# Raw-Bass graph-attention layer with residual and layernorm: factored softmax weights, byte-packed mask transpose, blocked PE aggregation, hand-written semaphores on all engines

A Trainium2 kernel in raw Bass, reviewed for correctness before it was run.

## The reference

~~~python
import numpy as np
import jax
import jax.numpy as jnp
def _softmax(x, axis=-1):
    return jax.nn.softmax(x, axis=axis)
def _gelu(x):
    return jax.nn.gelu(x, approximate=True)
def _silu(x):
    return jax.nn.silu(x)
def _sigmoid(x):
    return jax.nn.sigmoid(x)
def _layernorm(x, axis=-1, eps=1e-05):
    m = jnp.mean(x, axis=axis, keepdims=True)
    v = jnp.var(x, axis=axis, keepdims=True)
    return (x - m) / jnp.sqrt(v + eps)
def _scatter_add(tgt, idx, src, axis=0):
    return tgt.at[idx].add(src)
def _segment_sum(src, seg, n):
    return jax.ops.segment_sum(src, seg, n)
kernel_name = 'mk_adj_resnorm_d1_adj_r2_415a81'
def setup_inputs(seed: int=0):
    np.random.seed(seed)
    _w = jnp.asarray
    def _rec_inputs():
        import jax
        import jax.numpy as jnp
        _gk = jax.random.key(seed)
        x = 0.0002279 + 0.9999 * jax.random.normal(jax.random.fold_in(_gk, 1), (4096, 128), jnp.float32)
        _a = jax.random.bernoulli(jax.random.fold_in(_gk, 2), 0.00195312, (4096, 4096))
        _a = jnp.logical_or(_a, jnp.swapaxes(_a, -1, -2))
        _a = jnp.logical_or(_a, jnp.eye(4096, dtype=bool))
        adj = _a.astype(jnp.int32)
        return (x, adj)
    x, adj = _rec_inputs()
    def _L0_gnn_setup():
        import jax, jax.numpy as jnp
        import numpy as np
        N, D = (4096, 128)
        key = jax.random.key(seed)
        k1, k2, k3 = jax.random.split(key, 3)
        adj = jax.random.randint(k1, (N, N), 0, 2, dtype=jnp.int32)
        emb = jax.random.normal(k2, (N, D), dtype=jnp.float32)
        attn = jax.random.normal(k3, (2 * D, 1), dtype=jnp.float32)
        return {'adj': adj, 'emb': emb, 'attn': attn}
    _L0_gnn_all = _L0_gnn_setup()
    _L0_gnn_in = {k: v for k, v in _L0_gnn_all.items() if k in ('attn',)}
    del _L0_gnn_all
    return {'x': x, 'adj': adj, 'L0_gnn_attn': _L0_gnn_in['attn']}
def reference(x, adj, L0_gnn_attn):
    import jax
    import jax.numpy as jnp
    def _L0_gnn_ref(adj, emb, attn):
        import jax, jax.numpy as jnp
        import numpy as np
        N, D = (4096, 128)
        d = emb.shape[1]
        s_i = emb @ attn[:d]
        s_j = emb @ attn[d:]
        e = jax.nn.leaky_relu(s_i + s_j.T, negative_slope=0.2)
        neg_inf = jnp.float32(-1000000000.0)
        e = e + jnp.where(adj > 0, jnp.float32(0.0), neg_inf)
        alpha = jax.nn.softmax(e, axis=1)
        return alpha @ emb
    x = _layernorm(x + _L0_gnn_ref(adj, x, L0_gnn_attn), axis=-1)
    return x
_drawn_inputs = setup_inputs
def setup_inputs(seed=0):
    import zlib
    import numpy as np
    out = dict(_drawn_inputs(seed))
    spreads = {}
    factors = {}
    for name, (base, spread) in spreads.items():
        noise = np.random.default_rng([zlib.crc32(name.encode()), seed]).standard_normal(out[name].shape)
        drawn = base * np.exp(spread * noise) if base else spread * noise
        out[name] = jnp.asarray(drawn.astype(out[name].dtype))
    for name, factor in factors.items():
        out[name] = (out[name] * factor).astype(out[name].dtype)
    return out
~~~

## The kernel

A first version; none has passed the check yet.

The kernel computes attention over a 4096-node graph, adds the residual and normalises each row, without forming the logits. It factors exp(leaky_relu(s_i+s_j)) into a per-row term, `d_j` and `max(q_i, r_j)`, so that one Vector instruction per chunk yields unnormalised weights. ScalarE turns the int32 adjacency into bytes, and VectorE transposes four bytes at a time as 32-bit words, matching the interleaved `xj` node order. The PE accumulates numerator and denominator together in one bank per row tile, over blocks that grow from one to eight tiles, while the previous block is normalised and stored.

~~~python
import concourse.bass as bass
from concourse import mybir
from contextlib import ExitStack
def gat_kernel(nc: bass.Bass, x: bass.AP, adj: bass.AP, attn: bass.AP, out: bass.AP):
    fp32 = mybir.dt.float32
    i32 = mybir.dt.int32
    u8 = mybir.dt.uint8
    u32 = mybir.dt.uint32
    ALU = mybir.AluOpType
    ACT = mybir.ActivationFunctionType
    X = mybir.AxisListType.X
    P = 128
    N, D = x.shape
    TILES = N // P
    Q = 4
    QC = N // Q
    B = 32
    K = 4
    FB = QC // (B * K)
    CHUNKS = FB * K
    D1 = D + 1
    PITCH = D + 2
    BLOCKS = [1, 1, 2, 4, 8, 8, 8]
    FIRST = [sum(BLOCKS[:s]) for s in range(len(BLOCKS))]
    MAXT = max(BLOCKS)
    NB = len(BLOCKS)
    ADJ_SLOTS = 4
    BYTE_SLOTS = 2
    W_SLOTS = K
    SLOPE = 0.2
    EPS = 1e-5
    BANK = 512
    RB = N // BANK
    adj_v = adj.rearrange("(t g a) (q c) -> t q a g c", g=P // B, a=B, q=Q)
    xj_v = x.rearrange("(pb fb b k) d -> pb b fb k d", pb=Q, fb=FB, b=B)
    xi_v = x.rearrange("(t p) d -> p t d", p=P)
    out_v = out.rearrange("(t p) d -> p t d", p=P)
    with ExitStack() as ctx:
        def sb(name, shape, dt):
            return ctx.enter_context(nc.sbuf_tensor(name, shape, dt))
        def sem(name):
            return ctx.enter_context(nc.semaphore(name))
        adj_in = sb("adj_in", [P, ADJ_SLOTS, P // B, QC], i32)
        mask_bytes = sb("mask_bytes", [P, BYTE_SLOTS, P // B, QC], u8)
        mask_t = sb("mask_t", [P, 2, FB, MAXT * P, K], u8)
        weights = sb("weights", [P, W_SLOTS, MAXT * P], fp32)
        xj = sb("xj", [P, CHUNKS, PITCH], fp32)
        q_row = sb("q_row", [P, N], fp32)
        agg = sb("agg", [P, MAXT, PITCH], fp32)
        y = sb("y", [P, MAXT, D], fp32)
        attn_i = sb("attn_i", [P, 1], fp32)
        attn_iw = sb("attn_iw", [P, P], fp32)
        attn_j = sb("attn_j", [P, D], fp32)
        ident = sb("ident", [P, P], fp32)
        ones = sb("ones", [P, P], fp32)
        s_j = sb("s_j", [P, CHUNKS], fp32)
        r_j = sb("r_j", [P, CHUNKS], fp32)
        d_j = sb("d_j", [P, CHUNKS], fp32)
        smax = sb("smax", [P, 2], fp32)
        shift = sb("shift", [P, 2], fp32)
        rden = sb("rden", [P, MAXT], fp32)
        total = sb("total", [P, MAXT], fp32)
        neg_mean = sb("neg_mean", [P, MAXT], fp32)
        square_sum = sb("square_sum", [P, MAXT], fp32)
        variance = sb("variance", [P, MAXT], fp32)
        half = sb("half", [P, MAXT], fp32)
        rstd = sb("rstd", [P, MAXT], fp32)
        offset = sb("offset", [P, MAXT], fp32)
        sig_bias = sb("sig_bias", [P, 1], fp32)
        spare = mask_t[:, 1, :, :, :].rearrange("p f i k -> p (f i k)").bitcast(fp32)
        xT = spare[:, 0:N]
        prod = spare[:, N:2 * N]
        banks = [ctx.enter_context(nc.psum_tensor(f"bank{i}", [P, BANK], fp32)) for i in range(8)]
        x_loaded = sem("x_loaded")
        attn_loaded = sem("attn_loaded")
        xi_loaded = sem("xi_loaded")
        adj_loaded = [sem(f"adj_loaded{i}") for i in range(ADJ_SLOTS)]
        out_stored = sem("out_stored")
        ident_zeroed = sem("ident_zeroed")
        consts_ready = sem("consts_ready")
        attn_wide = sem("attn_wide")
        xT_in_psum = sem("xT_in_psum")
        xT_ready = sem("xT_ready")
        s_i_in_psum = sem("s_i_in_psum")
        products_ready = sem("products_ready")
        s_j_ready = sem("s_j_ready")
        row_max_ready = sem("row_max_ready")
        max_turned = sem("max_turned")
        max_found = sem("max_found")
        max_spread = sem("max_spread")
        shift_ready = sem("shift_ready")
        factors_ready = sem("factors_ready")
        q_exp_ready = sem("q_exp_ready")
        q_ready = sem("q_ready")
        xj_scaled = sem("xj_scaled")
        bytes_ready = sem("bytes_ready")
        mask_ready = sem("mask_ready")
        weights_ready = sem("weights_ready")
        weights_used = sem("weights_used")
        tile_summed = sem("tile_summed")
        tile_copied = sem("tile_copied")
        rden_ready = sem("rden_ready")
        y_ready = sem("y_ready")
        total_ready = sem("total_ready")
        mean_ready = sem("mean_ready")
        squares_ready = sem("squares_ready")
        variance_ready = sem("variance_ready")
        rstd_ready = sem("rstd_ready")
        offset_ready = sem("offset_ready")
        out_ready = sem("out_ready")
        block = ctx.enter_context(nc.Block())
        @block.sync
        def _(sp):
            for pb in range(Q):
                for fb in range(FB):
                    sp.dma_start(xj[B * pb:B * (pb + 1), fb * K:(fb + 1) * K, 0:D],
                                 xj_v[pb, :, fb, :, :]).then_inc(x_loaded, 16)
            sp.dma_start(attn_i[:], attn[0:D, :]).then_inc(attn_loaded, 16)
            sp.dma_start(attn_j[:], attn[D:2 * D, :].rearrange("d o -> o d").broadcast_to([P, D])).then_inc(attn_loaded, 16)
            def load_tile(t, slot):
                for q in range(Q):
                    sp.dma_start(adj_in[B * q:B * (q + 1), slot, :, :],
                                 adj_v[bass.ds(t, 1), q, :, :, :].rearrange("o a g c -> (o a) g c")
                                 ).then_inc(adj_loaded[slot], 16)
            for t in range(ADJ_SLOTS):
                load_tile(t, t)
            with sp.Fori(1, TILES // ADJ_SLOTS) as turn:
                for slot in range(ADJ_SLOTS):
                    sp.wait_ge(bytes_ready, (turn - 1) * ADJ_SLOTS + (slot + 1))
                    load_tile(turn * ADJ_SLOTS + slot, slot)
        @block.gpsimd
        def _(pool):
            nc.gpsimd.memset(ident[:], 0.0).then_inc(ident_zeroed, 1)
            nc.gpsimd.memset(ones[:], 1.0)
            nc.gpsimd.memset(half[:], -0.5)
            nc.gpsimd.memset(sig_bias[:], -100.0)
            pool.wait_ge(ident_zeroed, 1)
            nc.gpsimd.affine_select(out=ident[:], in_=ident[:], compare_op=ALU.not_equal, fill=1.0, base=0,
                                    pattern=[[-1, P]], channel_multiplier=1).then_inc(consts_ready, 1)
            nc.gpsimd.dma_start(y[:, 0:BLOCKS[0], :], xi_v[:, 0:BLOCKS[0], :]).then_inc(xi_loaded, 16)
            for s in range(NB):
                n = BLOCKS[s]
                pool.wait_ge(total_ready, s + 1)
                nc.gpsimd.tensor_scalar(neg_mean[:, 0:n], total[:, 0:n], -1.0 / D, 0.0,
                                        ALU.mult, ALU.add).then_inc(mean_ready, 1)
                pool.wait_ge(squares_ready, s + 1)
                nc.gpsimd.tensor_scalar(variance[:, 0:n], square_sum[:, 0:n], 1.0 / D, EPS,
                                        ALU.mult, ALU.add).then_inc(variance_ready, 1)
                pool.wait_ge(variance_ready, s + 1)
                nc.gpsimd.tensor_tensor(rstd[:, 0:n], variance[:, 0:n], half[:, 0:n], ALU.pow).then_inc(rstd_ready, 1)
                pool.wait_ge(rstd_ready, s + 1)
                nc.gpsimd.tensor_tensor(offset[:, 0:n], neg_mean[:, 0:n], rstd[:, 0:n],
                                        ALU.mult).then_inc(offset_ready, 1)
                if s + 1 < NB:
                    pool.wait_ge(out_stored, 16 * (s + 1))
                    nc.gpsimd.dma_start(y[:, 0:BLOCKS[s + 1], :],
                                        xi_v[:, FIRST[s + 1]:FIRST[s + 1] + BLOCKS[s + 1], :]).then_inc(xi_loaded, 16)
        @block.scalar
        def _(act):
            xT_v = xT.rearrange("d (pb fb b k) -> d fb k pb b", pb=Q, fb=FB, b=B)
            for fb in range(FB):
                act.wait_ge(xT_in_psum, fb + 1)
                for k in range(K):
                    last = nc.scalar.copy(xT_v[:, fb, k, :, :],
                                   banks[fb % 4][:, k * P:(k + 1) * P].rearrange("d (pb b) -> d pb b", pb=Q))
                last.then_inc(xT_ready, 1)
            act.wait_ge(shift_ready, 1)
            nc.scalar.activation(r_j[:], s_j[:], ACT.Exp, bias=shift[:, 0:1], scale=1 - SLOPE)
            nc.scalar.activation(d_j[:], s_j[:], ACT.Exp, bias=shift[:, 1:2], scale=SLOPE).then_inc(factors_ready, 1)
            nc.scalar.activation(xj[:, :, D], s_j[:], ACT.Exp, bias=shift[:, 1:2], scale=SLOPE)
            for rb in range(RB):
                act.wait_ge(s_i_in_psum, rb + 1)
                nc.scalar.activation(q_row[:, rb * BANK:(rb + 1) * BANK], banks[rb % (RB - 1)][:, :], ACT.Exp,
                                     bias=shift[:, 0:1], scale=SLOPE - 1).then_inc(q_exp_ready, 1)
            def to_bytes(t):
                act.wait_ge(adj_loaded[t % ADJ_SLOTS], 16 * Q * (t // ADJ_SLOTS + 1))
                if t >= BYTE_SLOTS:
                    act.wait_ge(mask_ready, t - BYTE_SLOTS + 1)
                nc.scalar.activation(mask_bytes[:, t % BYTE_SLOTS, :, :], adj_in[:, t % ADJ_SLOTS, :, :],
                                     ACT.Sigmoid, bias=sig_bias[:], scale=200.0).then_inc(bytes_ready, 1)
            def copy_sums(s):
                n, t0 = BLOCKS[s], FIRST[s]
                if s >= 1:
                    act.wait_ge(y_ready, s)
                for t in range(n):
                    if t < n - 1:
                        act.wait_ge(tile_summed, t0 - s + t + 1)
                    else:
                        act.wait_ge(weights_used, (s + 1) * CHUNKS)
                    nc.scalar.copy(agg[:, t, 0:D1], banks[t][:, 0:D1]).then_inc(tile_copied, 1)
            def finish(s):
                n, t0 = BLOCKS[s], FIRST[s]
                act.wait_ge(y_ready, s + 1)
                for t in range(n):
                    last = nc.scalar.activation(agg[:, t, 0:D], y[:, t, :], ACT.Identity, accum_out=total[:, t:t + 1])
                last.then_inc(total_ready, 1)
                act.wait_ge(mean_ready, s + 1)
                for t in range(n):
                    last = nc.scalar.activation(agg[:, t, 0:D], y[:, t, :], ACT.Square, bias=neg_mean[:, t:t + 1],
                                                accum_out=square_sum[:, t:t + 1])
                last.then_inc(squares_ready, 1)
                act.wait_ge(offset_ready, s + 1)
                for t in range(n):
                    last = nc.scalar.activation(y[:, t, :], y[:, t, :], ACT.Identity, bias=offset[:, t:t + 1],
                                                scale=rstd[:, t:t + 1])
                last.then_inc(out_ready, 1)
                act.wait_ge(out_ready, s + 1)
                act.dma_start(out_v[:, t0:t0 + n, :], y[:, 0:n, :]).then_inc(out_stored, 16)
            for t in range(FIRST[2]):
                to_bytes(t)
            for s in range(NB):
                copy_sums(s)
                ahead = range(FIRST[s + 2], FIRST[s + 2] + BLOCKS[s + 2]) if s + 2 < NB else []
                for t in ahead[:BYTE_SLOTS]:
                    to_bytes(t)
                finish(s)
                for t in ahead[BYTE_SLOTS:]:
                    to_bytes(t)
            act.wait_ge(out_stored, 16 * NB)
        @block.vector
        def _(dve):
            dve.wait_ge(attn_loaded, 32)
            dve.wait_ge(consts_ready, 1)
            nc.vector.tensor_scalar(attn_iw[:], ones[:], attn_i[:], None, ALU.mult).then_inc(attn_wide, 1)
            dve.wait_ge(x_loaded, 16 * Q * FB)
            nc.vector.tensor_tensor(prod.rearrange("p (c d) -> p c d", c=CHUNKS), xj[:, :, 0:D],
                                    attn_j[:].unsqueeze(1).broadcast_to([P, CHUNKS, D]),
                                    ALU.mult).then_inc(products_ready, 1)
            dve.wait_ge(products_ready, 1)
            nc.vector.reduce_sum(s_j[:], prod.rearrange("p (c d) -> p c d", c=CHUNKS), X).then_inc(s_j_ready, 1)
            dve.wait_ge(s_j_ready, 1)
            nc.vector.reduce_max(smax[:, 0:1], s_j[:], X).then_inc(row_max_ready, 1)
            dve.wait_ge(max_turned, 1)
            nc.vector.reduce_max(smax[0:1, 1:2], banks[7][0:1, 0:P], X).then_inc(max_found, 1)
            dve.wait_ge(max_spread, 1)
            nc.vector.tensor_scalar(shift[:, 0:1], banks[7][:, P:P + 1], SLOPE - 1, None, ALU.mult)
            nc.vector.tensor_scalar(shift[:, 1:2], banks[7][:, P:P + 1], -SLOPE, None, ALU.mult).then_inc(shift_ready, 1)
            dve.wait_ge(factors_ready, 1)
            nc.vector.tensor_tensor(xj[:, :, 0:D], xj[:, :, 0:D], d_j[:].unsqueeze(2).broadcast_to([P, CHUNKS, D]),
                                    ALU.mult).then_inc(xj_scaled, 1)
            dve.wait_ge(q_exp_ready, RB)
            nc.vector.tensor_scalar(q_row[:], q_row[:], 1.0, None, ALU.min).then_inc(q_ready, 1)
            def turn_mask(s, t):
                row = (t - FIRST[s]) * P
                dve.wait_ge(bytes_ready, t + 1)
                src = mask_bytes[:, t % BYTE_SLOTS, :, :].bitcast(u32).rearrange("p g (f w) -> p g f w", w=B)
                dst = mask_t[:, s % 2, :, :, :].rearrange("p f i k -> p f (i k)").bitcast(u32)
                nc.vector.transpose(dst[:, :, row:row + P].rearrange("p f (g a) -> p g f a", a=B),
                                    src).then_inc(mask_ready, 1)
            def finish(s):
                n, t0 = BLOCKS[s], FIRST[s]
                dve.wait_ge(tile_copied, t0 + n)
                nc.vector.reciprocal(rden[:, 0:n], agg[:, 0:n, D]).then_inc(rden_ready, 1)
                dve.wait_ge(rden_ready, s + 1)
                dve.wait_ge(xi_loaded, 16 * (s + 1))
                for t in range(n):
                    last = nc.vector.scalar_tensor_tensor(y[:, t, :], agg[:, t, 0:D], rden[:, t:t + 1],
                                                          y[:, t, :], ALU.mult, ALU.add)
                last.then_inc(y_ready, 1)
            dve.wait_ge(q_ready, 1)
            for t in range(BLOCKS[0]):
                turn_mask(0, t)
            for s in range(NB):
                n, t0 = BLOCKS[s], FIRST[s]
                dve.wait_ge(mask_ready, t0 + n)
                n_next = BLOCKS[s + 1] if s + 1 < NB else 0
                for f in range(FB):
                    for k in range(K):
                        c = f * K + k
                        g = s * CHUNKS + c
                        if g >= W_SLOTS:
                            dve.wait_ge(weights_used, g - W_SLOTS + 1)
                        nc.vector.scalar_tensor_tensor(
                            weights[:, k, 0:n * P], q_row[:, t0 * P:(t0 + n) * P], r_j[:, c:c + 1],
                            mask_t[:, s % 2, f, 0:n * P, k], ALU.max, ALU.mult).then_inc(weights_ready, 1)
                    if n_next >= FB // 2 and f % (FB // n_next) == FB // n_next - 1:
                        turn_mask(s + 1, FIRST[s + 1] + f // (FB // n_next))
                    if s >= 1 and f == 1:
                        finish(s - 1)
                if 0 < n_next < FB // 2:
                    for t in range(FIRST[s + 1], FIRST[s + 1] + n_next):
                        turn_mask(s + 1, t)
            finish(NB - 1)
        @block.tensor
        def _(pe):
            pe.wait_ge(consts_ready, 1)
            pe.wait_ge(x_loaded, 16 * Q * FB)
            for fb in range(FB):
                if fb >= 4:
                    pe.wait_ge(xT_ready, fb - 3)
                for k in range(K):
                    last = nc.tensor.transpose(banks[fb % 4][:, k * P:(k + 1) * P], xj[:, fb * K + k, 0:D], ident[:])
                last.then_inc(xT_in_psum, 1)
            pe.wait_ge(row_max_ready, 1)
            nc.tensor.transpose(banks[7][0:1, 0:P], smax[:, 0:1], ident[:]).then_inc(max_turned, 1)
            pe.wait_ge(max_found, 1)
            nc.tensor.matmul(banks[7][:, P:P + 1], ones[0:1, :], smax[0:1, 1:2], start=True, stop=True).then_inc(max_spread, 1)
            pe.wait_ge(attn_wide, 1)
            pe.wait_ge(xT_ready, FB)
            for rb in range(RB):
                if rb == RB - 1:
                    pe.wait_ge(q_exp_ready, 1)
                nc.tensor.matmul(banks[rb % (RB - 1)][:, :], attn_iw[:], xT[:, rb * BANK:(rb + 1) * BANK],
                                 start=True, stop=True).then_inc(s_i_in_psum, 1)
            pe.wait_ge(q_exp_ready, RB)
            pe.wait_ge(xj_scaled, 1)
            for s in range(NB):
                n, t0 = BLOCKS[s], FIRST[s]
                for c in range(CHUNKS):
                    pe.wait_ge(weights_ready, s * CHUNKS + c + 1)
                    for t in range(n):
                        if c == 0 and s >= 1 and t < BLOCKS[s - 1]:
                            pe.wait_ge(tile_copied, FIRST[s - 1] + t + 1)
                        last = nc.tensor.matmul(banks[t][:, 0:D1], weights[:, c % W_SLOTS, t * P:(t + 1) * P],
                                                xj[:, c, 0:D1], start=(c == 0), stop=(c == CHUNKS - 1))
                        if c == CHUNKS - 1 and t < n - 1:
                            last.then_inc(tile_summed, 1)
                    last.then_inc(weights_used, 1)
_INS = ['x', 'adj', 'L0_gnn_attn']
def kernel(**inputs):
    import numpy as _np
    import concourse.bacc as _bacc
    from concourse import mybir as _mybir
    from concourse.bass_utils import run_bass_kernel_spmd as _run
    nc = _bacc.Bacc("TRN2", target_bir_lowering=False, num_devices=1)
    arrays, args = {}, []
    for name in _INS:
        a = _np.ascontiguousarray(inputs[name])
        arrays[f"in_{name}_dram"] = a
        args.append(nc.dram_tensor(f"in_{name}_dram", a.shape, _mybir.dt.from_np(a.dtype), kind="ExternalInput").ap())
    args.append(nc.dram_tensor("out_0_dram", (4096, 128), _mybir.dt.float32, kind="ExternalOutput").ap())
    gat_kernel(nc, *args)
    r = _run(nc, [arrays], core_ids=[0])
    return r.results[0]["out_0_dram"]
~~~

## The check

The check is the build for the chip, then a run in the instruction-level simulator with its race detector on. The run must end, and the outputs must be finite and agree with the reference within bounds. The ways it can end:

A. it passes
B. a data race: two accesses to the same memory (SBUF, PSUM or DRAM) that nothing orders, a PSUM bank conflict among them
C. a semaphore race: a wait that different increments can meet, or an increment or clear that is not ordered with a wait and can change what the wait sees
D. deadlock or hang: instructions wait on each other for ever, whether the build finds the cycle, the simulator stops, or the run times out
E. NaN or inf turns up in an output or on the way
F. wrong values: finite, but they differ from the reference by more than the check allows
G. a read of memory that was never written or still holds another tile's data, or an access out of bounds
H. the build refuses the kernel: no space, an operand or instruction that the hardware rules do not allow, or a check of the builder such as low-precision accumulation
I. the chip stops the program with an error

## The review, before the run

**Layout.** A packed word at (f, w) holds columns `q*1024 + f*128 + w*4 + k`. After the 32x32 block transpose it sits on partition 32q+w at (f, row, k). `xj_v` puts node `pb*1024 + fb*128 + b*4 + k` on partition 32pb+b, chunk fb*4+k, so the two agree. `xT_v` restores natural order for `q_row`.

**Space.** SBUF comes to about 200,000 bytes per partition, under the roughly 208 KiB usable. The eight PSUM tensors fill the eight banks exactly.

**Setup aliases.** `xT` and `prod` live in mask slot 1, first overwritten by `turn_mask(1, 1)`. The PE's last read of `xT` precedes `q_exp_ready` 8, and DVE waits `q_exp_ready, RB` first. `xj` is scaled in place after `factors_ready`, which follows every xT copy and so every transpose. ACT's column D is disjoint from that write, and `q_exp_ready` covers it for the PE.

**PSUM.** Transposes reuse bank fb%4 after `xT_ready, fb - 3`. The eighth s_i matmul reuses bank 0 after `q_exp_ready, 1`. Bank 7 alternates PE and DVE through `max_turned`, `max_found` and `max_spread`. In the main loop each old bank waits `tile_copied, FIRST[s - 1] + t + 1`. BLOCKS never shrinks, so the other banks are idle. Each accumulation group owns its bank, so `start` clears nothing live.

**Weights.** DVE waits `weights_used, g - W_SLOTS + 1`, the release of chunk g-4, and c % 4 equals k. `tile_summed` gains n-1 per block, so the base `t0 - s` is right. The last tile uses `weights_used, (s + 1) * CHUNKS`.

**Masks and adjacency.** `to_bytes(t)` waits for the turn of tile t-2. SP reloads a slot after `bytes_ready` reaches the old tile plus one. Four DMAs share each `adj_loaded`, but ACT waits for the full 64 per round, and the next round starts only after that conversion. DVE overwrites mask slot s%2 in loop s+1 only after all block-s weights are used.

**Deadlock.** The tightest point is loop 3. Turns of tiles 8 and 9 precede `finish(2)`, and ACT converts both before its own `finish(2)`. Tile 10 is converted after ACT's finish, which of DVE needs only the finish at f == 1. Loops 4 and 5 repeat this. In loop 2, tiles 4 and 5 are converted before ACT's `finish(1)`, tiles 6 and 7 after it, and turns fall at f=1,3,5,7. The last loop has n_next = 0 and short-circuits before the division.

**Epilogue.** The `y` load waits `out_stored`, so one load or store is in flight per semaphore. `agg` scratch writes wait `y_ready`. Identity, Square and the final scale are separated by Pool round trips, which also order `neg_mean`, `variance` and `rstd`. `half` and `sig_bias` precede `consts_ready` in Pool order and reach their readers through the PE.

**Same-engine dependencies.** `products_ready`, `s_j_ready`, `q_ready`, `rden_ready`, `variance_ready` and `rstd_ready` each guard a read after write.

**Numerics.** exp(e) = exp(s_i)·d_j·max(exp(-0.8 s_i), exp(0.8 s_j)) up to constants. Clamping q at 1 matters only when q dominates every r, and then it cancels. With s near ±45, r is about 1e-30 at worst and q cannot overflow. Self-loops keep the denominator positive. Sigmoid(±100) gives bytes 1 and 0.

**Least trusted.** `nc.vector.transpose(dst[...], src)` on uint32 relies on bits moving unchanged. The Trainium skill's "VectorE: DVE Perf Modes" says integers pass through fp32 and are exact only below 2^24. If that held here, a word with bytes 3 and 0 both set would lose byte 0. At about 0.4% density that is roughly 65 edges. The same page's trick of copying bf16 as INT32 suggests same-dtype movement keeps bits. `ALU.pow` in a Pool `tensor_tensor`, the four-dimensional transpose pattern and the size-one merge `(o a)` are builder questions the code alone cannot close.

Chances: A 70%, B 5%, C 2%, D 3%, E 2%, F 7%, G 2%, H 8%, I 1%.

Forecast: A

## The result

The version passed the check.

## Why

The only run shown is the pass, so the build, the simulated schedule and the compared outputs are settled for this input. The reasons below come from the code. Each small slip named is not run.

**Reuse of the mask slot.** `mask_t` has two block slots. With `n_next` = 8 the first turn of a loop comes after the four weight instructions of f = 0. The last of them has g = 32s + 3, so `dve.wait_ge(weights_used, g - W_SLOTS + 1)` asks for 32s. By then the PE has used every weight of block s-1, so every Vector read of the slot about to be overwritten has finished. Placed ahead of those four instructions, the turn would have had a `weights_used` wait for only 32s - 4 before it.

**Setup memory inside slot 1.** `spare` holds 8192 fp32 words, exactly `xT` plus `prod`. Slot 1 is first written by the turn of tile 1, after loop 0. `dve.wait_ge(q_exp_ready, RB)` comes earlier, so all eight s_i products have read `xT`. The reduction of `prod` was awaited through `s_j_ready`.

**ScalarE against VectorE.** In loop 3 of VectorE, f = 0 turns tile 8, and f = 1 turns tile 9 and then runs `finish(2)`. ScalarE, after `copy_sums(2)`, converts `ahead[:BYTE_SLOTS]`, tiles 8 and 9, and only then runs its own `finish(2)`. Had it converted only tile 8 first, VectorE would stand at tile 9's `bytes_ready` wait, ahead of its `finish(2)`. ScalarE would stand at `act.wait_ge(y_ready, s + 1)`, ahead of tile 9's conversion. Each would wait for the other for ever.

**Finished sums.** `tile_summed` gains n-1 per block, so the running base is `t0 - s`. Block 3 starts at 4 - 3 = 1, which matches block 2's single increment. The last tile waits instead for `weights_used, (s + 1) * CHUNKS`. A base of `t0` would have asked for more increments than had been made.

**PSUM.** The next block's first matmul into an old bank waits for `tile_copied, FIRST[s - 1] + t + 1`. Each tile owns a whole bank, so `start=(c == 0)` cannot clear another group's state.

**Shared DMA semaphores.** Four DMAs raise one `adj_loaded` semaphore, but the wait asks for the whole `16 * Q` of each round. The next round's loads are held by `bytes_ready`, so a later DMA cannot fill an earlier one's count.

**Numbers.** After dividing out a row factor, the weight is `d_j` times max(q_i, r_j). Every r_j is at most 1 up to rounding, so a clamped q already dominated all of them and cancels in the quotient.

**Not settled.** The build accepted `ALU.pow` in the Pool `tensor_tensor`, the four-dimensional transpose pattern and the `(o a)` merge. The pass fits a transpose that keeps all 32 bits, but the mask bytes themselves are not shown. A few lost edges of small weight could stay inside the bounds.

## On a chip

The pass leaves open whether the Vector transpose moves `uint32` words unchanged on a chip: the Trainium skill's "VectorE: DVE Perf Modes" says integer operands are converted to fp32 and are exact only below 2^24, and gives no case of a 32-bit integer transpose. Whether ScalarE's Sigmoid, written as `u8`, gives exactly 0 and 1 at ±100 on the chip also rests on nothing shown.

## The review in hindsight

The forecast was right. What decided it was counting rather than trust in the structure. The deadlock paragraph placed the turns of tiles 8 and 9 against `finish(2)` on both engines, and the mask paragraph tied the overwrite to all weights of the block being used. The three builder questions it left open were answered by the build.

One numeric step was thin. "r is about 1e-30 at worst" and "Self-loops keep the denominator positive" leave out the factor `d_j`. With s = ±45, exp(-72) is about 5e-32 and `d_j` is about 1.5e-8. The smallest product is then near 1e-39, below the normal fp32 range. A row's denominator is set by its largest neighbour, so this extreme needs every neighbour of a row to be at the bottom at once, and the row's own q_i to be as small as r. The pass agrees that it did no harm on this input, but the sentence did not show it.

The doubt about the `uint32` transpose was well placed and was worked out in numbers. The pass lowers it without removing it for a chip.

## What to carry to other kernels

When two engines each interleave production for the next block with the finish of the last one, write both instruction orders side by side and check that every item needed before the finish is produced before it. When a buffer is reused under a wait meant for another resource, compute the smallest count that wait guarantees at the exact point of the overwrite. When several DMAs share a semaphore, wait for the full sum of all those in flight and hold back the next round until that wait has been passed.
